# A change to a kernel

A Trainium2 kernel in raw Bass. Each change is traced through the code before it is run; then its result is given, and at the end why.

## The inputs

The reference program's inputs, by name, type and shape:

~~~text
x: float32 [2, 1024, 256]
cond_1024: float32 [2, 256]
L0_cond_Wx: float32 [256, 1024]
L0_cond_Wh: float32 [256, 1024]
L0_cond_b: float32 [1024]
L1_cond_W_router: float32 [8, 512]
L1_cond_router_bias: float32 [8]
L1_cond_s_w1: float32 [2, 512, 256]
L1_cond_s_w3: float32 [2, 512, 256]
L1_cond_s_w2: float32 [2, 256, 512]
L1_cond_r_w1: float32 [8, 256, 256]
L1_cond_r_w2: float32 [8, 256, 256]
~~~

## The kernel

This version passes the check below. Parts that the changes do not touch are left out, as marked.

~~~python
from contextlib import ExitStack
import numpy as np
import concourse.bass as bass
from concourse import mybir
ALU = mybir.AluOpType
ACT = mybir.ActivationFunctionType
F32 = mybir.dt.float32
F16 = mybir.dt.float16
U32 = mybir.dt.uint32
AX = mybir.AxisListType
P = 128
B, T, D = 2, 1024, 256
KC = D // P
H4 = 4 * D
MC = H4 // P
HC = KC * B
GATES = MC * B
G, F, O, I = range(4)
PARTS = 2
LOW_COPIES, HIGH_COPIES = 12, 7
APART = 16
EARLY = 2
BESIDE = 384
LO = 2.0 ** 12
NTOK = B * T
BANK = 512
TS = 64
TT = TS * B
NT = T // TS
HS = 8
PIECES = TS // HS
NE = 8
FSH = 1024
NQ = FSH // P
HR = 256
RC = HR // P
F_OF, G_OF, C_OF = 1, 2, 3
I_OF, O_OF = 1, 2
TF_OF, TO_OF, TC_OF = 1, 2, 3
LOGITS = 1
LT = 3
UP1 = {3 * q + 2: q for q in range(NQ)}
UP3 = {3 * q + 3: q for q in range(NQ)}
SILU = {3 * q + 3: q for q in range(NQ)}
TIMES = {3 * q + 4: q for q in range(NQ)}
DOWN_SH = {3 * q + 7 if q < NQ - 1 else 3 * q + 8: q for q in range(NQ)}
SPREAD = {26: (0, 1), 34: (2, 3), 43: (4, 5), 47: (6,), 49: (7,)}
ROUTED = (27, 30, 35, 39, 44, 48, 52, 56)
UP_R0 = {s: e for e, s in enumerate(ROUTED)}
UP_R1 = {s + 1: e for e, s in enumerate(ROUTED)}
GATE = {s + 2: e for e, s in enumerate(ROUTED)}
DOWN_R0 = {s + 2: e for e, s in enumerate(ROUTED[1:] + (ROUTED[-1] + 2,))}
DOWN_R1 = {s + 1: e for s, e in DOWN_R0.items()}
LAST = max(DOWN_R1)
MF = MC // 2
XW_FIRST = [(1, m) for m in range(MC)] + [(n, m) for n in range(2, NT) for m in range(MF)]
TERMS = ((0, 0), (0, 1), (1, 0))
PIECES_XW = [(m, c, j) for m in range(MF, MC) for c in range(KC) for j in range(len(TERMS))]
PER = KC * len(TERMS)
XW = {0: PIECES_XW[:PER], 4: PIECES_XW[PER:2 * PER]}
XW.update({5 + i: [p] for i, p in enumerate(PIECES_XW[2 * PER:])})
XW_END = {s: p[-1][0] for s, p in XW.items() if p[-1][1:] == (KC - 1, len(TERMS) - 1)}
XMAX_N = 256
NX, NW = KC * NTOK // XMAX_N, KC * H4 // XMAX_N
MAX_OF = NX + NW
TOP_ROW = MAX_OF + 2
SCALES = MAX_OF + 9
HI = {SCALES + 7 + i: i for i in range(NW)}
LO_OF = {SCALES + 8 + i: i for i in range(2 * NW)}
SPLIT_HI, SPLIT_LO = (60, 21), ((61, 63), (23, 26))
STAGE_AT = 6
WARM_UP, ROW_AT, ALL_AT = 56, 3, 5
ROUTER, ROUTER_AT = 26, 4
BETWEEN = (5, 8, 11, 14)
EDGE = {0: 2, 1: 1, TS - 1: 3}
LATE_BANKS, LAG, WARM = 5, 2, 8
def router_at(s):
    return s - ROUTER_AT + sum(b < s for b in BETWEEN)
def cond_resid_kernel(nc, xT, condT, wx, wh, bT, wr, rb, sw1, sw3, sw2, rw1, rw2, eye, iota, outT):
    with ExitStack() as ctx:
        def sb(name, shape, dt=F32):
            return ctx.enter_context(nc.sbuf_tensor(name, shape, dt))
        def sem(name):
            return ctx.enter_context(nc.semaphore(name))
        def bank(name, n=1):
            return ctx.enter_context(nc.psum_tensor(name, [P, n * BANK], F32))
        gates = bank("gates", 4)
        up_sh, up_rt, acc_lg, xw_next = (bank(n) for n in ("up_sh", "up_rt", "acc_lg", "xw_next"))
        def beside(q, n, at=BESIDE):
            return gates[:, q * BANK + at:q * BANK + at + n]
        parts = [beside(q, HC * PARTS, 0) for q in range(4)]
        i_sum, o_sum = (parts[q].rearrange("p (c j) -> p c j", j=PARTS)[:, :, PARTS - 1] for q in (I, O))
        gf_seed = gates.rearrange("p (q n) -> p q n", n=BANK)[:, 0:O, 0:HC * PARTS]
        g_sum, f_sum = (beside(q, HC * PARTS) for q in (G, F))
        tf = beside(F, HC, BESIDE + 32)
        fac, cs = (beside(I, HC * 3, BESIDE + 32 * j).rearrange("p (c j) -> p c j", j=3) for j in (0, 1))
        tc = beside(I, HC, BESIDE + 64)
        xw_first = [xw_next[:, 0:TT], up_rt[:, 0:TT]]
        a1, a3 = up_sh[:, 0:TT], up_rt[:, 0:TT]
        acc = acc_lg[:, 0:KC * TT]
        logits = acc_lg[:, KC * TT:KC * TT + NE]
        gb_ps = [up_sh[:, j * TT:(j + 1) * TT] for j in range(4)]
        late_up = [(up_sh, up_rt, xw_next, gates[:, 0:BANK], gates[:, BANK:2 * BANK])[j % LATE_BANKS][:, 0:2 * TT] for j in range(NE + NQ)]
        late_gb = [gates[:, 2 * BANK + e * TT:2 * BANK + (e + 1) * TT] for e in range(NE)]
        x_sb = sb("x_sb", [P, KC, NTOK + 2 * TT])
        xw = sb("xw", [P, (T + TS) * GATES])
        cond_sb = sb("cond_sb", [P, HC])
# ... lines 108 to 112 left out
        wx_part = [sb("wx_hi", [P, KC, H4], F16), sb("wx_lo", [P, KC, H4], F16)]
        x_part = [sb("x_hi", [P, KC, TT], F16), sb("x_lo", [P, KC, TT], F16)]
        b_sb = sb("b_sb", [P, MC])
        b_twice = sb("b_twice", [P, KC])
# ... lines 117 to 135 left out
        largest = sb("largest", [P, MAX_OF])
        first_banks = (up_sh, up_rt, xw_next, gates[:, O * BANK:(O + 1) * BANK])
        wh_times_lo = xw[:, TS * GATES:TS * GATES + KC * H4].rearrange("p (k n) -> p k n", k=KC)
        hw0 = sb("hw0", [P, GATES])
# ... lines 140 to 146 left out
        to = sb("to", [P, HC])
# ... lines 148 to 150 left out
        h_part = sb("h_part", [P, 2, KC, HS * B])
        x_new = sb("x_new", [P, KC, TT])
        xt = sb("xt", [P, KC, TT])
        rt = sb("rt", [P, 10, NE])
# ... lines 155 to 163 left out
        hid_rt = sb("hid_rt", [P, 2, RC, TT])
        osb = sb("osb", [P, KC, TT])
        def late(j, n=1):
            return xw[:, j * TT:(j + n) * TT]
        late_th, late_uu, late_hs = ([late(3 * q + j) for q in range(NQ)] for j in range(3))
        late_ge, late_hr = ([late(3 * NQ + 4 * e + 2 * j, 2).rearrange("p (c t) -> p c t", c=RC) for e in range(NE)] for j in range(2))
        s_lw, s_xw0, s_x = sem("wh_loaded"), sem("wx_loaded"), sem("x_loaded")
        s_in, s_mw = sem("router_loaded"), sem("moe_weights_loaded")
        s_scale, s_hi, s_lo = sem("scales_ready"), sem("weights_hi_ready"), sem("weights_lo_ready")
        s_xmax, s_wxs = sem("x_looked_over"), sem("wx_scale_ready")
        s_parts, s_xpart = sem("next_x_hi_ready"), sem("next_x_in_parts")
        s_link, s_own = sem("vector_setup_step"), sem("vector_step_done")
        s_setup = sem("vector_setup_done")
        s_lw0, s_eye, s_warm = sem("first_half_of_wh_loaded"), sem("eye_loaded"), sem("zeros_ready")
        s_row, s_one, s_top = sem("maxima_in_one_row"), sem("largest_of_all"), sem("largest_on_all_partitions")
        s_xwp0, s_xwc0 = sem("first_xw_product"), sem("first_xw_copied")
        s_hhi, s_hlo = sem("h_hi_ready"), sem("h_lo_ready")
        s_mul, s_mulio, s_sum, s_tanh = sem("f_g_multiplied"), sem("i_o_multiplied"), sem("f_g_c_summed"), sem("f_o_c_tanh")
        s_scan, s_seeded = sem("scan_operands_ready"), sem("i_seeds_in_place")
        s_piece, s_staged, s_added = sem("piece_of_steps_done"), sem("piece_staged"), sem("h_added_to_x")
        s_xt = sem("tile_copied")
        s_xwp, s_xwe = sem("xw_product"), sem("xw_copied")
        s_cond = sem("cond_spread")
        s_lg, s_lc, s_lt = sem("logits"), sem("logits_clamped"), sem("logits_tanh")
        s_chain = sem("vector_router_step")
        s_gate = sem("gates_ready")
        s_up, s_up3, s_act = sem("up_for_scalar"), sem("up_w3_done"), sem("activated")
        s_hs, s_hr = sem("shared_hidden_step"), sem("routed_hidden_ready")
        s_dn = sem("mixture_summed")
        s_gb = sem("late_gates_spread")
        s_fin, s_st, s_free = sem("tile_finished"), sem("tile_stored"), sem("output_buffer_free")
        def wx_slice(w, i, n):
            w = w[:].rearrange("p k g -> p (k g)")
            return w[:, i * KC * H4 // n:(i + 1) * KC * H4 // n]
        def take_back(eng, s, n):
            eng.wait_ge(s, n)
            eng.sem_inc(s, -n)
        block = ctx.enter_context(nc.Block())
        @block.sync
        def _(sp):
            sp.dma_start(wh_sb[:, 0, :], wh[:, 0, :]).then_inc(s_lw0, 16)
            for dst, src in ((wh_sb[:, 1, :], wh[:, 1, :]), (cond_sb[:], condT)):
                sp.dma_start(dst, src).then_inc(s_lw, 16)
            for dst, src in ((x_sb[:, :, 0:TT], xT[:, :, 0:TT]), (wx_sb[:], wx), (b_sb[:], bT)):
                sp.dma_start(dst, src).then_inc(s_xw0, 16)
            for dst, src in ((wr_sb[:], wr), (rb_sb[:], rb), (iota_sb[:], iota)):
                sp.dma_start(dst, src).then_inc(s_in, 16)
            sp.dma_start(x_sb[:, :, TT:NTOK], xT[:, :, TT:NTOK]).then_inc(s_x, 16)
            for dst, src in ((sw1_sb, sw1), (sw3_sb, sw3), (sw2_sb, sw2), (rw1_sb, rw1), (rw2_sb, rw2)):
                sp.dma_start(dst[:], src).then_inc(s_mw, 16)
            for n in range(NT - 1):
                sp.sem_inc(s_free, 1)
                take_back(sp, s_fin, KC)
                sp.dma_start(outT[:, :, n * TT:(n + 1) * TT], osb[:]).then_inc(s_st, 16)
                take_back(sp, s_st, 16)
            sp.sem_inc(s_free, 1)
            for c in range(KC):
                sp.wait_ge(s_fin, c + 1)
                sp.dma_start(outT[:, c, (NT - 1) * TT:NTOK], osb[:, c, :]).then_inc(s_st, 16)
            sp.wait_ge(s_st, 16 * KC)
        @block.gpsimd
        def _(pool):
            g = nc.gpsimd
            g.memset(x_sb[:, :, NTOK:NTOK + 2 * TT], 0.0).then_inc(s_added, 1)
            g.memset(xw[:, T * GATES:(T + TS) * GATES], 0.0).then_inc(s_added, 1)
            pool.wait_ge(s_added, 1)
            g.tensor_tensor(x_new[:, 0, 0:B], x_sb[:, 0, NTOK:NTOK + B], x_sb[:, 0, NTOK + B:NTOK + 2 * B], ALU.add).then_inc(s_added, 1)
            pool.wait_ge(s_xwc0, MC + 1)
            take_back(pool, s_added, 3)
            def stage(q, first):
                g.tensor_tensor(seeds[:, q % 2, :, :, 1].rearrange("p s g -> p (s g)"), xw[:, first],
                                unit.broadcast_to([P, HS * GATES]), ALU.mult).then_inc(s_staged, 1)
            def piece(q, tile):
                pool.wait_ge(s_piece, 2 * q + 1)
                first = tile * (TS * GATES) + ((q + 1) * HS + 1) * GATES
                stage(q + 1, slice(first, first + HS * GATES))
                pool.wait_ge(s_piece, 2 * q + 2)
                g.tensor_tensor(h_part[:, q % 2].rearrange("p k (s b) -> p k s b", b=B),
                                h32[:, q % 2, :, :].rearrange("p s (k b) -> p k s b", b=B),
                                half_lo.rearrange("p (k s b) -> p k s b", k=1, s=1).broadcast_to([P, KC, HS, B]),
                                ALU.mult).then_inc(s_added, 1)
                pool.wait_ge(s_added, 2 * q + 1)
                g.tensor_tensor(x_new[:, :, q * HS * B:(q + 1) * HS * B], h_part[:, q % 2],
                                x_sb[:, :, tile * TT + q * HS * B:tile * TT + (q + 1) * HS * B], ALU.add).then_inc(s_added, 1)
            def finish():
                pool.wait_ge(s_added, 2 * PIECES)
                g.tensor_copy(xt[:], x_new[:]).then_inc(s_xt, 1)
                take_back(pool, s_piece, 2 * PIECES)
                take_back(pool, s_added, 2 * PIECES)
            for q in range(PIECES):
                piece(q, 0)
            finish()
            for it in range(1, NT - 1):
                for q in range(PIECES):
                    piece(q, it)
                finish()
            for q in range(PIECES - 1):
                piece(q, NT - 1)
        @block.scalar
        def _(act):
            activation = nc.scalar.activation
            nc.scalar.dma_start(eye_sb[:], eye).then_inc(s_eye, 16)
            nc.scalar.preload_act_table(ACT.Gelu)
            act.wait_ge(s_scale, 4)
            for dst, src, by in ((wh_hi[:, :, 0:D], wh_sb[:, :, 0:D], wh_g), (wh_times_lo[:, :, 0:D], wh_sb[:, :, 0:D], wh_g_lo),
                                 (wh_hi[:, :, D:H4], wh_sb[:, :, D:H4], s_wh),
                                 (wh_times_lo[:, :, D:2 * D], wh_sb[:, :, D:2 * D], s_wh_lo),
                                 (wh_small[:], wh_hi[:, :, 2 * D:H4], 1.0 / LO)):
                if dst.dtype is F16 and src.dtype is F16:
                    act.wait_ge(s_hi, 4)
                activation(dst, src, ACT.Identity, scale=by).then_inc(s_hi, 1)
            act.wait_ge(s_scale, 5)
            by_unit = nc.scalar.alloc_register("by_unit")
            nc.scalar.reg_load(by_unit, to_tanh[0:1, :].bitcast(U32))
            def last_of(sums):
                return sums.rearrange("p (c j) -> p c j", j=PARTS)[:, :, PARTS - 1]
            def lstm(s):
                act.wait_ge(s_sum, 3 * s + F_OF)
                activation(tf, last_of(f_sum), ACT.Tanh, scale=by_unit).then_inc(s_tanh, 1)
                act.wait_ge(s_sum, 3 * s + G_OF)
                activation(addend[:, :, 0:2], last_of(g_sum).rearrange("p (c o) -> p c o", o=1).broadcast_to([P, HC, 2]),
                           ACT.Tanh, scale=by_unit).then_inc(s_scan, 1)
                act.wait_ge(s_mulio, 2 * s + I_OF)
                activation(fac[:, :, 1], i_sum, ACT.Tanh, scale=by_unit).then_inc(s_scan, 1)
                act.wait_ge(s_mulio, 2 * s + O_OF)
                activation(to[:], o_sum, ACT.Tanh, scale=by_unit).then_inc(s_tanh, 1)
                act.wait_ge(s_sum, 3 * s + C_OF)
                activation(tc, cs[:, :, 2], ACT.Tanh, scale=0.5).then_inc(s_tanh, 1)
            def first_tile(s):
                if s < len(XW_FIRST):
                    n, m = XW_FIRST[s]
                    if s == 0:
                        act.wait_ge(s_lo, 3)
                    act.wait_ge(s_xwp, s + 1)
                    activation(xw[:, n * TS * GATES:(n + 1) * TS * GATES].rearrange("p (t g) -> p t g", g=GATES)[:, :, m * B:(m + 1) * B],
                               xw_first[s % 2].rearrange("p (t b) -> p t b", b=B), ACT.Identity,
                               bias=b_twice[:, m:m + 1] if m < KC else b_sb[:, m:m + 1], scale=2.0 if m < KC else 1.0).then_inc(s_xwe, 1)
                if s in HI:
                    if HI[s] == 0:
                        act.wait_ge(s_wxs, 1)
                    activation(wx_slice(wx_part[0], HI[s], NW), wx_slice(wx_sb, HI[s], NW), ACT.Identity, scale=s_wx).then_inc(s_hi, 1)
            def mixture(s, xw_at=None):
                if s == LT:
                    act.wait_ge(s_lc, 1)
                    activation(rt[:, 1, :], rt[:, 0, :], ACT.Tanh, scale=-1.0 / 64).then_inc(s_lt, 1)
                if s in UP1:
                    act.wait_ge(s_up, UP1[s] + 1)
                    activation(th[:], a1, ACT.Tanh, scale=0.5).then_inc(s_act, 1)
                if s in XW_END and xw_at is not None:
                    m = XW_END[s]
                    act.wait_ge(s_xwp, m - MF + 1)
                    activation(xw_at[:, :, m * B:(m + 1) * B], xw_next[:, 0:TT].rearrange("p (t b) -> p t b", b=B), ACT.Identity,
                               bias=b_sb[:, m:m + 1], scale=xw_scale[:, 0:1]).then_inc(s_xwe, 1)
                if s in UP_R1:
                    act.wait_ge(s_up, NQ + UP_R1[s] + 1)
                    activation(ge[:], up_rt[:, 0:RC * TT].rearrange("p (c t) -> p c t", c=RC), ACT.Gelu).then_inc(s_act, 1)
            def split_hi(tile):
                activation(x_part[0][:], x_sb[:, :, (tile + 2) * TT:(tile + 3) * TT], ACT.Identity, scale=s_xin).then_inc(s_parts, 1)
            for s in range(TS):
                lstm(s)
                first_tile(s)
                if s == SPLIT_HI[0]:
                    split_hi(0)
            take_back(act, s_sum, 3 * TS)
            take_back(act, s_mulio, 2 * TS)
            take_back(act, s_xwp, len(XW_FIRST))
            for it in range(1, NT):
                xw_at = xw[:, (it + 1) * (TS * GATES):(it + 2) * (TS * GATES)].rearrange("p (t g) -> p t g", g=GATES)
                for s in range(TS):
                    lstm(s)
                    mixture(s, xw_at)
                    if s == SPLIT_HI[1] and it < NT - 1:
                        split_hi(it)
                take_back(act, s_sum, 3 * TS)
                take_back(act, s_mulio, 2 * TS)
                take_back(act, s_up, NQ + NE)
                take_back(act, s_xwp, MC - MF)
                take_back(act, s_lc, 1)
            act.wait_ge(s_lc, 1)
            activation(rt[:, 1, :], rt[:, 0, :], ACT.Tanh, scale=-1.0 / 64).then_inc(s_lt, 1)
            for e in range(NE):
                act.wait_ge(s_up, e + 1)
                activation(late_ge[e], late_up[e].rearrange("p (c t) -> p c t", c=RC), ACT.Gelu).then_inc(s_act, 1)
            for q in range(NQ):
                act.wait_ge(s_up, NE + q + 1)
                activation(late_th[q], late_up[NE + q][:, 0:TT], ACT.Tanh, scale=0.5).then_inc(s_act, 1)
        @block.vector
        def _(dve):
            v = nc.vector
            done = [0]
            def by_batch(columns):
                return columns.rearrange("p (k b) -> p k b", b=B)
            def link(ins):
                done[0] += 1
                ins.then_inc(s_link, 1)
                dve.wait_ge(s_link, done[0])
            def power(stage, at, top):
                if stage == 0:
                    ins = v.tensor_scalar(scale[:, 0, at], top, 2.0 ** -40, None, ALU.max)
                if stage == 1:
                    ins = v.tensor_scalar(scale[:, 1, at].bitcast(U32), scale[:, 0, at].bitcast(U32), 0x7F800000, None, ALU.bitwise_and)
                if stage == 2:
                    ins = v.reciprocal(scale[:, 2, at], scale[:, 1, at])
                if stage == 3:
                    ins = v.tensor_scalar(scale[:, 3, at], scale[:, 2, at], 2.0 ** 13, None, ALU.mult)
                link(ins)
            v.memset(x_part[1][:], 0.0).then_inc(s_warm, 1)
            link(v.memset(wx_part[1][:, 0, 0:BESIDE], 0.0))
            link(v.memset(seeds[:], 0.0))
            link(v.memset(part_fac[:, :, 0], 0.0))
            link(v.memset(part_fac[:, :, 1], 1.0 / LO))
            link(v.memset(ones[:], 1.0))
            link(v.memset(c_now[:], 0.0))
            link(v.memset(half_lo, 0.5 / LO))
            link(v.memset(hh[:], 0.0))
            dve.wait_ge(s_lw0, 16)
            v.tensor_reduce(wmax[:, 0:1], wh_sb[:, 0, :], AX.X, ALU.max, apply_absolute_value=True).then_inc(s_setup, 1)
            dve.wait_ge(s_lw, 32)
            v.tensor_reduce(wmax[:, 1:2], wh_sb[:, 1, :], AX.X, ALU.max, apply_absolute_value=True).then_inc(s_setup, 1)
            dve.wait_ge(s_row, 1)
            v.tensor_reduce(largest_of[:, 0:1], wh_row, AX.X, ALU.max).then_inc(s_one, 1)
# ... lines 385 to 402 left out
            def first_xw(m):
                dve.wait_ge(s_xwp0, m + 2)
                v.tensor_scalar(xw[:, 0:TS * GATES].rearrange("p (t g) -> p t g", g=GATES)[:, :, m * B:(m + 1) * B],
                                first_banks[m % len(first_banks)][:, 0:TT].rearrange("p (t b) -> p t b", b=B),
                                b_sb[:, m:m + 1], 2.0 if m < KC else 1.0, ALU.add, ALU.mult).then_inc(s_xwc0, 1)
            def lo_of(lo, hi, at):
                dve.wait_ge(s_hi, at)
                v.scalar_tensor_tensor(wh_lo[:, :, lo:hi], wh_hi[:, :, lo:hi], -LO, wh_times_lo[:, :, lo:hi],
                                       ALU.mult, ALU.add).then_inc(s_lo, 1)
            for m in range(MC):
# ... lines 413 to 419 left out
                if m == 5:
                    lo_of(D, 2 * D, 4)
            dve.wait_ge(s_xwc0, MC)
            v.tensor_tensor(xw[:, 0:GATES], xw[:, 0:GATES], hw0[:], ALU.add).then_inc(s_xwc0, 1)
            dve.wait_ge(s_lg, 1)
            link(v.tensor_copy(tpart[:], logits))
            dve.wait_ge(s_xwc0, MC + 1)
            for q in range(4):
                ins = v.tensor_scalar(parts[q].rearrange("p (c j) -> p c j", j=PARTS)[:, :, 1], xw[:, q * HC:(q + 1) * HC], unit, None,
# ... lines 429 to 491 left out
            def mixture(s, tile, ch):
# ... lines 493 to 515 left out
                for c, step in enumerate((LAST, LAST + 1)):
                    if s == step:
                        if c == 0:
                            dve.wait_ge(s_dn, tile)
                            dve.wait_ge(s_free, tile)
                        v.tensor_tensor(osb[:, c, :], acc[:, c * TT:(c + 1) * TT], xt[:, c, :], ALU.add).then_inc(s_fin, 1)
            def summed(dst, q):
                return v.tensor_tensor_scan(dst, part_fac[:].rearrange("p c j -> p (c j)"), parts[q], 0.0, ALU.mult, ALU.add)
            def lstm(s, tile, ch=None, final=False):
# ... lines 525 to 535 left out
                if final:
                    for c in range(KC):
                        v.scalar_tensor_tensor(x_new[:, c, TT - HS * B:TT - B].rearrange("p (s b) -> p s b", b=B),
                                               h32[:, piece % 2, 0:HS - 1, c * B:(c + 1) * B], half_lo,
                                               x_sb[:, c, NTOK - HS * B:NTOK - B].rearrange("p (s b) -> p s b", b=B),
                                               ALU.mult, ALU.add).then_inc(s_xt, 1)
                else:
# ... lines 543 to 554 left out
                if final:
                    dve.wait_ge(s_own, 2 * n + 2)
                    v.scalar_tensor_tensor(x_new[:, :, TT - B:TT], by_batch(h_now), half_lo, x_sb[:, :, NTOK - B:NTOK],
                                           ALU.mult, ALU.add).then_inc(s_xt, 1)
                    return
# ... lines 560 to 567 left out
            def first_tile(s):
                if s == 0:
                    dve.wait_ge(s_x, 16)
                if s < MAX_OF:
                    k, t = divmod(s * XMAX_N, NTOK)
                    src = x_sb[:, k, t:t + XMAX_N] if s < NX else wx_slice(wx_sb, s - NX, NW)
                    v.tensor_reduce(largest[:, s:s + 1], src, AX.X, ALU.max, apply_absolute_value=True).then_inc(s_xmax, 1)
                if s == MAX_OF:
                    dve.wait_ge(s_xmax, MAX_OF)
# ... lines 577 to 596 left out
            def split_lo(k, tile):
                dve.wait_ge(s_parts, tile + 1)
                ins = v.scalar_tensor_tensor(x_part[1][:, k, :], x_sb[:, k, (tile + 2) * TT:(tile + 3) * TT], s_xin,
                                             x_part[0][:, k, :], ALU.mult, ALU.subtract)
                if k == KC - 1:
                    ins.then_inc(s_xpart, 1)
# ... lines 603 to 607 left out
            ch = [0]
            for it in range(1, NT):
                for s in range(TS):
                    lstm(s, it, ch, it == NT - 1 and s == TS - 1)
                    mixture(s, it, ch)
                    if s in SPLIT_LO[1] and it < NT - 1:
                        split_lo(SPLIT_LO[1].index(s), it)
            late_done, late_acts = [ch[0]], (NT - 1) * (NQ + NE)
            def late_link(ins, wait=True):
                late_done[0] += 1
                ins.then_inc(s_chain, 1)
                if wait:
                    dve.wait_ge(s_chain, late_done[0])
            dve.wait_ge(s_lg, NT + 1)
            late_link(v.tensor_tensor(t0, logits, tpart[:], ALU.add))
            v.tensor_scalar(lg, t0, 80.0, -80.0, ALU.min, ALU.max).then_inc(s_lc, 1)
            dve.wait_ge(s_lt, NT)
            late_link(v.tensor_scalar(num, nl, 1.0, None, ALU.add), False)
            late_link(v.tensor_scalar(dn, nl, -1.0, 1.0, ALU.mult, ALU.add))
# ... lines 627 to 639 left out
            late_link(v.scalar_tensor_tensor(mask, iota_sb[:], if8[:, 1:2], t1, ALU.is_equal, ALU.add))
            late_link(v.tensor_tensor(t0, sg, mask, ALU.mult))
            late_link(v.tensor_reduce(total, t0, AX.X, ALU.add))
            late_link(v.tensor_scalar(guarded, total, 1e-9, None, ALU.add), False)
            late_link(v.tensor_scalar(share, total, 1e-9, 0.25, ALU.is_gt, ALU.mult), False)
            late_link(v.tensor_scalar(half, total, 1e-9, 0.125, ALU.is_le, ALU.mult))
            late_link(v.reciprocal(inverse, guarded), False)
            late_link(v.tensor_scalar(t1, mask, half, None, ALU.mult))
            late_link(v.tensor_tensor(weight, inverse, share, ALU.mult))
            v.scalar_tensor_tensor(gfull[:], t0, weight, t1, ALU.mult, ALU.add).then_inc(s_gate, 1)
            def shared(q):
                dve.wait_ge(s_act, late_acts + NE + q + 1)
                v.scalar_tensor_tensor(late_uu[q], late_th[q], 1.0, late_up[NE + q][:, 0:TT], ALU.add, ALU.mult).then_inc(s_hs, 1)
                dve.wait_ge(s_hs, 2 * q + 1)
                v.scalar_tensor_tensor(late_hs[q], late_uu[q], 1.0 / 16, late_up[NE + q][:, TT:2 * TT], ALU.mult, ALU.mult).then_inc(s_hs, 1)
            def routed(e):
                dve.wait_ge(s_gb, 1)
                v.tensor_tensor(late_hr[e], late_ge[e], late_gb[e].rearrange("p (c t) -> p c t", c=1).broadcast_to([P, RC, TT]),
                                ALU.mult).then_inc(s_hr, 1)
            for q in range(NQ):
                if q == NQ - 1:
                    routed(NE - 2)
                    routed(NE - 1)
                shared(q)
                if 1 <= q < NQ - 1:
                    routed(q - 1)
            dve.wait_ge(s_free, NT)
            dve.wait_ge(s_dn, NT)
            for c in range(KC):
                v.tensor_tensor(osb[:, c, :], acc[:, c * TT:(c + 1) * TT], x_new[:, c, :], ALU.add).then_inc(s_fin, 1)
        @block.tensor
        def _(pe):
            mm = nc.tensor.matmul
            def copies(q, m, n):
                at = gates[:, q * BANK:q * BANK + n * APART].rearrange("p (r w) -> p r w", w=APART)
                return at[:, :, m * B * PARTS:(m + 1) * B * PARTS].rearrange("p r (b j) -> p r b j", j=PARTS)
            def low(q):
                n = LOW_COPIES
                for m in range(KC):
                    for c in range(KC):
                        mm(copies(q, m, n)[:, :, :, 0], wh_lo[:, c, (q * KC + m) * P:(q * KC + m + 1) * P],
                           hh[:, c, 1:2, :].broadcast_to([P, n, B]), start=False, stop=False, skip_group_check=True)
            def high(q, n):
                for m in range(KC):
                    for c in range(KC):
                        last = mm(copies(q, m, n)[:, :, :, 0:2],
                                  wh_hi[:, c, (q * KC + m) * P:(q * KC + m + 1) * P],
                                  hh[:, c, :, :].rearrange("p (r j) b -> p r b j", r=1).broadcast_to([P, n, B, 2]),
                                  start=False, stop=True, skip_group_check=True)
                return last
            def one_column(q, blocks):
                for m, c in blocks:
                    w = slice((q * KC + m) * P, (q * KC + m + 1) * P)
                    for part, half in ((wh_lo[:, c, w], 1), (wh_hi[:, c, w], 1)):
                        mm(copies(q, m, LOW_COPIES)[:, :, :, 1], part, hh[:, c, half:half + 1, :].broadcast_to([P, LOW_COPIES, B]),
                           start=False, stop=False, skip_group_check=True)
            def and_low(q, n):
                for m in range(KC):
                    for c in range(KC):
                        w = slice(((q - O) * KC + m) * P, ((q - O) * KC + m + 1) * P)
                        last = mm(copies(q, m, n)[:, :, :, 1], wh_small[:, c, w], hh[:, c, 0:1, :].broadcast_to([P, n, B]),
                                  start=False, stop=True, skip_group_check=True)
                return last
            def beside_up(n):
                for j in range(n):
                    mm(up_sh[:, TT:BANK], wh_hi[:, 0, j * P:(j + 1) * P], wh_hi[:, 1, 0:BANK - TT], start=True, stop=True)
            def product(ps, w, at):
                for c in range(KC):
                    last = mm(ps, w[:, c, at:at + P], xt[:, c, :], start=(c == 0), stop=(c == KC - 1))
                return last
            def down(w, hid, first, last):
                for k in range(KC):
                    ins = mm(acc[:, k * TT:(k + 1) * TT], w[:, k * P:(k + 1) * P], hid, start=(first and k == 0), stop=last,
                             skip_group_check=True)
                return ins
            def mixture(s, tile):
                if s == LOGITS:
                    take_back(pe, s_xt, 1)
                    for c in range(KC):
                        last = mm(logits, xt[:, c, :], wr_sb[:, c, :], start=(c == 0), stop=(c == KC - 1))
                    last.then_inc(s_lg, 1)
                if s in UP1:
# ... lines 722 to 734 left out
                if s in SPREAD:
# ... lines 736 to 740 left out
                    for ex in SPREAD[s]:
                        mm(gb_ps[ex % 4], gfull[:, ex:ex + 1].broadcast_to([P, P]), eye_sb[:], start=True, stop=True)
                if s in UP_R0:
                    ex = UP_R0[s]
# ... lines 745 to 747 left out
                        pe.wait_ge(s_hs, 2 * NQ)
                    product(up_rt[:, 0:TT], rw1_sb, ex * HR)
                if s in UP_R1:
                    ex = UP_R1[s]
                    product(up_rt[:, TT:2 * TT], rw1_sb, ex * HR + P).then_inc(s_up, 1)
                for step, half_of in ((DOWN_R0, 0), (DOWN_R1, 1)):
                    if s in step:
                        ex = step[s]
                        pe.wait_ge(s_hr, ex + 1)
                        last = down(rw2_sb[:, ex * RC + half_of, :], hid_rt[:, ex % 2, half_of, :], False, s == LAST)
                        if s == LAST:
                            last.then_inc(s_dn, 1)
                if tile < NT:
                    copied = len(XW_FIRST) + (tile - 1) * (MC - MF)
                    if s == 0:
                        take_back(pe, s_xpart, 1)
                    for m, c, j in XW.get(s, []):
                        first, final = (c, j) == (0, 0), (c, j) == (KC - 1, len(TERMS) - 1)
                        if first:
                            pe.wait_ge(s_xwe, copied + m - MF)
                        of_w, of_x = TERMS[j]
                        last = mm(xw_next[:, 0:TT], wx_part[of_w][:, c, m * P:(m + 1) * P], x_part[of_x][:, c, :],
                                  start=first, stop=final)
                        if final:
                            last.then_inc(s_xwp, 1)
            pe.wait_ge(s_link, 1)
            for q in range(4):
                mm(gates[:, q * BANK:q * BANK + BESIDE], wx_part[1][:, 0, 0:P], wx_part[1][:, 0, 0:BESIDE], start=True, stop=True)
            pe.wait_ge(s_warm, 1)
            for _ in range(WARM_UP):
                mm(up_sh[:, 0:TT], x_part[1][:, 0, :], x_part[1][:, 1, :], start=True, stop=True)
            def to_row(row, j, at):
                return mm(row[:, j * P:(j + 1) * P], wmax[:, at:at + 1], eye_sb[:], start=True, stop=True)
            def to_all(top, at, n):
                mm(top, ones[:], largest_of[:, at:at + n], start=True, stop=True).then_inc(s_top, 1)
            pe.wait_ge(s_lw0, 16)
            pe.wait_ge(s_lw, 32)
            for m in range(MC):
                if m == ROW_AT:
                    pe.wait_ge(s_eye, 16)
                    pe.wait_ge(s_setup, 2)
                    to_row(wh_row, 0, 0)
                    to_row(wh_row, 1, 1).then_inc(s_row, 1)
                if m == ALL_AT:
                    pe.wait_ge(s_one, 1)
                    to_all(wh_top, 0, 1)
                for c in range(KC):
                    last = mm(acc_lg[:, m * B:(m + 1) * B], wh_sb[:, c, m * P:(m + 1) * P],
                              cond_sb[:, c * B:(c + 1) * B], start=(c == 0), stop=(c == KC - 1))
            last.then_inc(s_xwp0, 1)
            pe.wait_ge(s_scale, 1)
            pe.wait_ge(s_xw0, 48)
            for m in range(MC):
                if m >= len(first_banks):
                    pe.wait_ge(s_xwc0, m - len(first_banks) + 1)
                for c in range(KC):
                    last = mm(first_banks[m % len(first_banks)][:, 0:TT], wx_sb[:, c, m * P:(m + 1) * P], x_sb[:, c, 0:TT],
                              start=(c == 0), stop=(c == KC - 1))
                last.then_inc(s_xwp0, 1)
            pe.wait_ge(s_in, 16 * 3)
            pe.wait_ge(s_cond, 1)
            for c in range(KC):
                last = mm(logits, cexp[:, c, :], wr_sb[:, KC + c, :], start=(c == 0), stop=(c == KC - 1))
            last.then_inc(s_lg, 1)
            def lstm(s, tile):
                blocks = [(m, c) for m in range(KC) for c in range(KC)]
                n = tile * TS + s
                pe.wait_ge(s_hhi, n + 1)
                low(F)
                low(G)
                one_column(O, blocks[:EARLY // 2])
                pe.wait_ge(s_hlo, n + 1)
                high(F, 1).then_inc(s_mul, 1)
                high(G, HIGH_COPIES).then_inc(s_mul, 1)
                pe.wait_ge(s_seeded, n)
                one_column(I, blocks)
                and_low(I, 1).then_inc(s_mulio, 1)
                one_column(O, blocks[EARLY // 2:])
                and_low(O, 1).then_inc(s_mulio, 1)
            def first_tile(s):
                if s < len(XW_FIRST):
                    n, m = XW_FIRST[s]
                    if s >= 2:
                        pe.wait_ge(s_xwe, s - 1)
                    for c in range(KC):
                        last = mm(xw_first[s % 2], wx_sb[:, c, m * P:(m + 1) * P], x_sb[:, c, n * TT:(n + 1) * TT],
                                  start=(c == 0), stop=(c == KC - 1))
                    last.then_inc(s_xwp, 1)
                if s == TOP_ROW:
                    pe.wait_ge(s_setup, 4)
                    to_row(x_row, 0, 2)
                if s == TOP_ROW + 1:
                    to_row(x_row, 1, 3).then_inc(s_row, 1)
                if s == TOP_ROW + 5:
                    pe.wait_ge(s_one, 2)
                    to_all(x_top, 1, 2)
            for s in range(TS):
                if s == 0:
                    pe.wait_ge(s_hhi, 1)
                    pe.sem_inc(s_mul, 2)
                    pe.sem_inc(s_mulio, 2)
                    pe.wait_ge(s_x, 16)
                else:
                    if s == 1:
                        pe.wait_ge(s_lo, 3)
                        pe.wait_ge(s_hi, 5)
                    lstm(s, 0)
                first_tile(s)
            pe.wait_ge(s_mw, 16 * 5)
            pe.wait_ge(s_lo, 3 + len(LO_OF))
            for it in range(1, NT):
                for s in range(TS):
                    lstm(s, it)
                    mixture(s, it)
                    if s in EDGE:
                        beside_up(EDGE[s])
                take_back(pe, s_hs, 2 * NQ)
                take_back(pe, s_hr, NE)
            late_acts = (NT - 1) * (NQ + NE)
            beside_up(WARM)
            def late_product(ps, w, at):
                for c in range(KC):
                    last = mm(ps, w[:, c, at:at + P], x_new[:, c, :], start=(c == 0), stop=(c == KC - 1))
                return last
            def routed_up(e):
                if e >= LATE_BANKS:
                    pe.wait_ge(s_act, late_acts + e - LATE_BANKS + 1)
                late_product(late_up[e][:, 0:TT], rw1_sb, e * HR)
                late_product(late_up[e][:, TT:2 * TT], rw1_sb, e * HR + P).then_inc(s_up, 1)
            def shared_up(q):
                if q < LATE_BANKS:
                    pe.wait_ge(s_act, late_acts + NE + q - LATE_BANKS + 1)
                else:
                    pe.wait_ge(s_hs, 2 * (q - LATE_BANKS) + 2)
                late_product(late_up[NE + q][:, 0:TT], sw1_sb, q * P)
                late_product(late_up[NE + q][:, TT:2 * TT], sw3_sb, q * P).then_inc(s_up, 1)
            def shared_down(q):
                pe.wait_ge(s_hs, 2 * q + 2)
                for c in range(KC):
                    ins = mm(acc[:, c * TT:(c + 1) * TT], sw2_sb[:, q, c * P:(c + 1) * P], late_hs[q], start=(q == 0 and c == 0),
                             stop=(q == NQ - 1), skip_group_check=True)
                if q == NQ - 1:
                    ins.then_inc(s_dn, 1)
            def routed_down(e):
                pe.wait_ge(s_hr, e + 1)
                for half_of in range(RC):
                    for c in range(KC):
                        mm(acc[:, c * TT:(c + 1) * TT], rw2_sb[:, e * RC + half_of, c * P:(c + 1) * P], late_hr[e][:, half_of, :],
                           start=False, stop=False, skip_group_check=True)
            take_back(pe, s_xt, KC + 1)
            pe.wait_ge(s_added, 2 * (PIECES - 1))
            for c in range(KC):
                last = mm(logits, x_new[:, c, :], wr_sb[:, c, :], start=(c == 0), stop=(c == KC - 1))
            last.then_inc(s_lg, 1)
            for e in range(NE):
                routed_up(e)
            for q in range(NQ):
                shared_up(q)
                if q == LAG - 1:
                    pe.wait_ge(s_gate, 1)
                    for e in range(NE):
                        last = mm(late_gb[e], gfull[:, e:e + 1].broadcast_to([P, P]), eye_sb[:], start=True, stop=True)
                    last.then_inc(s_gb, 1)
                if q >= LAG:
                    shared_down(q - LAG)
# ... lines 913 to 917 left out
def kernel(x, cond_1024, L0_cond_Wx, L0_cond_Wh, L0_cond_b, L1_cond_W_router, L1_cond_router_bias,
# ... lines 919 to 921 left out
    def rows(a):
        a = np.asarray(a)
        return np.ascontiguousarray(a.reshape(a.shape[0] // P, P, -1).transpose(1, 0, 2))
    def gate_order(a):
        i, f, o, g = np.split(np.asarray(a), 4, axis=-1)
        return np.concatenate([g, f, o, i], axis=-1)
    s_w1, s_w3, s_w2, r_w1, r_w2 = (np.asarray(a) for a in (L1_cond_s_w1, L1_cond_s_w3, L1_cond_s_w2, L1_cond_r_w1, L1_cond_r_w2))
    arrays = {
        "xT": rows(np.asarray(x).transpose(2, 1, 0).reshape(D, NTOK)),
        "condT": rows(np.asarray(cond_1024).T).reshape(P, HC),
        "wx": rows(gate_order(L0_cond_Wx)),
# ... lines 933 to 945 left out
    args = [nc.dram_tensor(n, a.shape, mybir.dt.from_np(a.dtype), kind="ExternalInput").ap() for n, a in arrays.items()]
    args.append(nc.dram_tensor("outT", (P, KC, NTOK), F32, kind="ExternalOutput").ap())
    cond_resid_kernel(nc, *args)
    r = run_bass_kernel_spmd(nc, [arrays], core_ids=[0])
    got = r.results[0]["outT"]
    return np.ascontiguousarray(got.transpose(1, 0, 2).reshape(D, T, B).transpose(2, 1, 0))
~~~

## The check

Each version is built for the chip and then run in the instruction-level simulator with its race detector on. The run must end, and the outputs must be finite and agree with the reference within bounds. A version can fail by a data race, a semaphore race, a deadlock, NaN or inf, wrong values, a read of memory that it has not written, or a refusal by the build. The simulator fills memory that was never written with NaN and refuses most reads of bytes that still belong to an earlier tile.

## Change 1, to the kernel above

~~~diff
--- before.py
+++ after.py
@@ -69,7 +69,8 @@
 LO_OF = {SCALES + 8 + i: i for i in range(2 * NW)}
 SPLIT_HI, SPLIT_LO = (60, 21), ((61, 63), (23, 26))
 STAGE_AT = 6
-WARM_UP, ROW_AT, ALL_AT = 56, 3, 5
+WARM_UP, ROW_AT, ALL_AT = 28, 3, 5
+FILL_X, FILL_STEP = 8, 16
 ROUTER, ROUTER_AT = 26, 4
 BETWEEN = (5, 8, 11, 14)
 EDGE = {0: 2, 1: 1, TS - 1: 3}
@@ -217,9 +218,8 @@
                 sp.dma_start(outT[:, :, n * TT:(n + 1) * TT], osb[:]).then_inc(s_st, 16)
                 take_back(sp, s_st, 16)
             sp.sem_inc(s_free, 1)
-            for c in range(KC):
-                sp.wait_ge(s_fin, c + 1)
-                sp.dma_start(outT[:, c, (NT - 1) * TT:NTOK], osb[:, c, :]).then_inc(s_st, 16)
+            sp.wait_ge(s_fin, 1)
+            sp.dma_start(outT[:, 0, (NT - 1) * TT:NTOK], osb[:, 0, :]).then_inc(s_st, 16)
             sp.wait_ge(s_st, 16 * KC)
         @block.gpsimd
         def _(pool):
@@ -347,6 +347,8 @@
             for q in range(NQ):
                 act.wait_ge(s_up, NE + q + 1)
                 activation(late_th[q], late_up[NE + q][:, 0:TT], ACT.Tanh, scale=0.5).then_inc(s_act, 1)
+            act.wait_ge(s_fin, KC)
+            nc.scalar.dma_start(outT[:, 1, (NT - 1) * TT:NTOK], osb[:, 1, :]).then_inc(s_st, 16)
         @block.vector
         def _(dve):
             v = nc.vector
@@ -774,8 +776,10 @@
             for q in range(4):
                 mm(gates[:, q * BANK:q * BANK + BESIDE], wx_part[1][:, 0, 0:P], wx_part[1][:, 0, 0:BESIDE], start=True, stop=True)
             pe.wait_ge(s_warm, 1)
-            for _ in range(WARM_UP):
-                mm(up_sh[:, 0:TT], x_part[1][:, 0, :], x_part[1][:, 1, :], start=True, stop=True)
+            def zeros(n):
+                for _ in range(n):
+                    mm(up_sh[:, 0:KC * TT], x_part[1][:, 0, :], x_part[1][:].rearrange("p k t -> p (k t)"), start=True, stop=True)
+            zeros(WARM_UP)
             def to_row(row, j, at):
                 return mm(row[:, j * P:(j + 1) * P], wmax[:, at:at + 1], eye_sb[:], start=True, stop=True)
             def to_all(top, at, n):
@@ -795,6 +799,7 @@
                     last = mm(acc_lg[:, m * B:(m + 1) * B], wh_sb[:, c, m * P:(m + 1) * P],
                               cond_sb[:, c * B:(c + 1) * B], start=(c == 0), stop=(c == KC - 1))
             last.then_inc(s_xwp0, 1)
+            zeros(FILL_X)
             pe.wait_ge(s_scale, 1)
             pe.wait_ge(s_xw0, 48)
             for m in range(MC):
@@ -843,6 +848,8 @@
                     to_all(x_top, 1, 2)
             for s in range(TS):
                 if s == 0:
+                    pe.wait_ge(s_xwc0, 5)
+                    zeros(FILL_STEP)
                     pe.wait_ge(s_hhi, 1)
                     pe.sem_inc(s_mul, 2)
                     pe.sem_inc(s_mulio, 2)
~~~

### Trace

1. The diff, hunk by hunk.
 - Constants: `WARM_UP` goes from 56 to 28; `FILL_X = 8` and `FILL_STEP = 16` are new.
 - Sync queue: the loop over `c` for the last tile becomes one wait `s_fin >= 1` and one store of `osb[:, 0, :]`; `s_st >= 32` stays.
 - Scalar queue: after the last `late_th`, a new wait `s_fin >= KC` and a store of `osb[:, 1, :]` counted on `s_st`.
 - Tensor queue: `zeros(n)` writes `up_sh[:, 0:256]` instead of `up_sh[:, 0:128]`; it reads `x_part[1]`.
 - Tensor queue: `zeros(FILL_X)` comes before the wait on `s_scale`.
 - Tensor queue: at `s == 0`, a wait `s_xwc0 >= 5`, then `zeros(FILL_STEP)`.

2. Operands of `zeros`. `TT = 64 * 2 = 128` and `KC = 2`. `x_part[1]` is F16 `[128, 2, 128]`, so the stationary operand is 128x128 and the moving one is `[128, 256]`. The output is 256 fp32 columns, 1024 bytes, inside one 2 KiB bank. The Trainium skill allows up to 512 output columns per matmul. The operands are legal.

3. Who writes `x_part[1]` before it is read? `v.memset(x_part[1][:], 0.0).then_inc(s_warm, 1)` fills both `k` halves, and `pe.wait_ge(s_warm, 1)` precedes all three calls. The next shown writer is `split_lo`, first at steps 61 and 63. It follows many steps whose vector work consumes counts given by tensor products queued after the fill. Matmuls complete in program order by the Trainium skill's TensorE page, so the fills have read by then. This access closes.

4. Does `zeros(FILL_X)` meet another engine in `up_sh`? The earlier warm-up products are on the same queue. The first xw product, with `m = 0`, writes `up_sh` later on that same queue with `start=True`, which overwrites. `first_xw(0)` reads only after `s_xwp0 >= 2`, so it reads the product and not the zeros. The condition products went to `acc_lg`. The row `wh_row` was consumed before `s_one >= 1`, which the queue awaited at `m == 5`. The location of `wh_top` is in lines left out; if it lay in `up_sh`, the fill would precede the guard `s_scale >= 1`. The printed lines do not settle that, so no finding rests on it.

5. Does `zeros(FILL_STEP)` overwrite a product not yet copied? `first_banks[m % 4]` is `up_sh` for `m = 0` and `m = 4`. `first_xw` adds one to `s_xwc0` per block in order, so 5 means that blocks 0 to 4 have been copied. Blocks 5, 6 and 7 use `up_rt`, `xw_next` and the O bank. The count suits the bank exactly, and no printed line takes `s_xwc0` back.

6. Can that wait hang? `first_xw(4)` needs `s_xwp0 >= 6`, all of which come from products queued before the new wait. The logits product that gives `s_lg` is also earlier. No printed dependency points from block 4 to a later tensor instruction. It closes.

7. The final stores: is `s_st` right? The Sync queue took back 16 after each of the first 15 stores, with `NT = 16`. The last two stores add 16 each, one from Sync and one from Scalar, and `s_st >= 32` requires both in full. Sharing the count is harmless here because only the total is awaited.

8. Does `osb[:, 1, :]` exist when Scalar stores it? In the intended order, `dve.wait_ge(s_free, NT)` precedes the last two additions, each adding 1 to `s_fin`. Value 2 then means both halves are written. The intended count is correct, but `s_fin` is not used only once.

9. Which increments can bring `s_fin` to 2? In the loop with `it = 15`, the mixture of tile 14 adds one at `LAST` and one at `LAST + 1`. The last key of `DOWN_R0` is 58 + 2 = 60, so `LAST` is 61 and the increments come at steps 61 and 62. `s_fin` is then 2 until Sync executes `take_back(sp, s_fin, KC)` with `n = 14`, which subtracts 2. The final additions raise it to 2 again. So the new `act.wait_ge(s_fin, KC)` can be met by tile 14's pair or by tile 15's pair.

10. Is the subtraction ordered before Scalar reaches that wait? Scalar's preceding waits are on `s_up`, up to `NE + 8`. The last comes from `shared_up(7)`, which waits `s_hs >= 2 * (7 - 5) + 2 = 6`, that is `shared(2)` on Vector. The chain through `s_act`, `s_hs`, `s_up`, `s_gate` and `s_gb` stays among Tensor, Scalar and Vector. None of these printed waits needs Sync after tile 14.

11. Could `s_free` supply the order? Sync adds its 15th count to `s_free` before the `take_back` with `n = 14`. The mixture at `it = 15` waits `s_free >= 15`, so it shows only that this count came. The 16th count follows the subtraction and tile 14's store. Vector waits for it with `dve.wait_ge(s_free, NT)` after all `shared` and `routed` calls, and Scalar's arrival does not depend on that line. Its only consequence is the final `s_fin` pair, the very increments that the wait cannot distinguish from the old ones. The order is missing.

12. Consequence. If Sync is late, Scalar passes on the stale 2 and stores `osb[:, 1, :]` while tile 14's data is there, or while Vector rewrites it. On usual timing Sync subtracts soon after step 62, long before Scalar finishes the late phase, so values would probably be right. The former loop had both wait and subtraction on Sync in queue order; moving half of it to Scalar loses that order.

13. Weighing. The fills close on `s_warm`, `s_xwc0 >= 5` and tensor queue order, save for the unseen place of `wh_top`. The subtraction of `s_fin` by Sync is unordered with Scalar's wait on every schedule, even where timing hides it. A data race on `osb` is possible only after that wait passes early. The forecast is that the check reports a semaphore race on `s_fin`.

Verdict before the run: it fails with a semaphore race (chance of passing: 17 in 100).

### Result

The version failed with a semaphore race.

~~~text
SemaphoreRace: Activation (I-12249) waits for semaphore $150 tile_finished >= 2 but is not ordered after SP (I-153) (decremented it to 0), which can make it false again: on hardware the wait may pass before that, after it, or never.
~~~

## Trying a fix

Step 11 found this: SP's decrement of `tile_finished` to 0 is the tile-14 `take_back(sp, s_fin, KC)`, unordered with Activation's new `act.wait_ge(s_fin, KC)`. Scalar needs that order first; the 16th count of `s_free`, queued after the subtraction and never taken back, supplies it.

~~~diff
--- before.py
+++ after.py
@@ -348,4 +348,5 @@
                 act.wait_ge(s_up, NE + q + 1)
                 activation(late_th[q], late_up[NE + q][:, 0:TT], ACT.Tanh, scale=0.5).then_inc(s_act, 1)
+            act.wait_ge(s_free, NT)
             act.wait_ge(s_fin, KC)
             nc.scalar.dma_start(outT[:, 1, (NT - 1) * TT:NTOK], osb[:, 1, :]).then_inc(s_st, 16)
~~~

`s_free >= 16` needs all 16 of Sync's increments, so every subtraction from `s_fin` and `s_st` precedes Scalar's wait and store. Only the last two additions can then make `s_fin` 2. Sync's 16th count needs tile 14's store, not Scalar's late work beyond this point, so no cycle arises. The remaining risk is a fault hidden in the fills, likely only through the unprinted place of `wh_top`. Chance of passing: 90 in 100.

The patched version passed the check.

The patched version passed; it was not run on a chip. The patch cures the fault: the last two additions alone can now satisfy Scalar's wait. It gives up nothing of the change, since Vector already waits for `s_free` to reach `NT` before those additions, and the split stores remain. It also puts Scalar's count on `s_st` after Sync's last `take_back(sp, s_st, 16)`. The fills were run only together with the stores.

## Why change 1 failed

The deciding rule comes from the message: a wait must be ordered with a decrement that can make it false again. Before the change, the wait for the last tile and the subtraction both stood on Sync, in program order.

The Trainium skill's architecture page says that engines synchronize only through semaphores, so a chip could store `osb[:, 1, :]` too early; this was not run.

The trace in hindsight. The forecast was right. Steps 9 to 11 decided it: two pairs can bring `s_fin` to 2, and nothing orders Scalar after the subtraction between them; recounted, these hold.

Step 7 is false for the failing version: "Sharing the count is harmless here because only the total is awaited". Tile 14's `take_back(sp, s_st, 16)` also waits on `s_st`, so an early Scalar store could supply counts to that wait before tile 14's store has landed. In the patched version Scalar's store comes after that subtraction, through `s_free`.

Step 4 left the place of `wh_top` open, in left-out lines; the pass of the patched version, with the fills unchanged, closes that for the check. Step 3 leans on vector lines partly left out.

To carry over. When a wait moves to another engine, check whether its semaphore is also decremented, and whether the new engine is ordered after the last decrement before the increments it means to wait for.
